# A change to a kernel

A Trainium2 kernel in Tile. Each change is traced through the code before it is run; then its result is given, and at the end why.

## The inputs

From the reference program:

~~~python
kernel_name = 'mk_adaln_d1_jaxref_r8_b2aa2c'
~~~

The reference program's inputs, by name, type and shape:

~~~text
L0_attn_x: float32 [32, 256, 128]
L0_attn_W_qkv: float32 [3072, 128]
L0_attn_b_qkv: float32 [3072]
L0_attn_W_o: float32 [128, 1024]
L0_attn_b_o: float32 [128]
L0_ffn_gate_weight: float32 [32, 128]
L0_ffn_gate_bias: float32 [32]
L0_ffn_w_gate: float32 [32, 128, 64]
L0_ffn_w_up: float32 [32, 128, 64]
L0_ffn_w_down: float32 [32, 64, 128]
L0_ffn_shared_w_gate: float32 [128, 64]
L0_ffn_shared_w_up: float32 [128, 64]
L0_ffn_shared_w_down: float32 [64, 128]
L0_ffn_anchor_w_gate: float32 [16, 128, 32]
L0_ffn_anchor_w_up: float32 [16, 128, 32]
L0_ffn_anchor_w_down: float32 [16, 32, 128]
L0_c: float32 [32, 128]
L0_wmod: float32 [128, 768]
~~~

## The kernel

This version passes the check below. Parts that the changes do not touch are left out, as marked.

~~~python
from contextlib import ExitStack
import concourse.bass as bass
import concourse.tile as tile
from concourse import mybir
from concourse._compat import with_exitstack
from concourse.masks import make_identity
F32 = mybir.dt.float32
U32 = mybir.dt.uint32
AF = mybir.ActivationFunctionType
ALU = mybir.AluOpType
AX = mybir.AxisListType
PSUM = bass.MemoryType.PSUM
DRAM = bass.MemoryType.DRAM
P = 128
B, S, D = 32, 256, 128
H, DH = 16, 64
E, EI = 32, 64
NG = 4
EPG = E // NG
TOPK = 6
L, LI = 16, 32
SI = 64
CH = 512
NT = CH // P
BPC = CH // S
BLK = 32
NCH = B * S // CH
NP = H // 2
NE = E * EI // P
NA = L * LI // P
LN_EPS = 1e-5
RMS_EPS = 1.1920929e-07
BIG = 1e30
FILL = 2e30
MARK = 3e30
LISTS = 2 * B * S // CH + NG - 1
EARLY = 6
FIRST = 2 * (EARLY + 1) - (NG - 1)
LEVELS = (6, 8, 10, 12, 14, 15)
SPAN = B * S + CH
GW = EPG + L // NG + 1
OWN = 16
ROW = D + (NG - 1) * GW + OWN
NOWHERE = 4.0 * B * S
MAXT = B * S // CH
# ... lines 46 to 69 left out
):
# ... lines 71 to 74 left out
    const = ctx.enter_context(tc.tile_pool(name="const", bufs=1))
    wpool = ctx.enter_context(tc.tile_pool(name="weights", bufs=1))
    keep = ctx.enter_context(tc.tile_pool(name="keep", bufs=1))
    dram = ctx.enter_context(tc.tile_pool(name="scratch", bufs=1, space=DRAM))
    xin = ctx.enter_context(tc.tile_pool(name="xin", bufs=4))
    nin = ctx.enter_context(tc.tile_pool(name="nin", bufs=1))
    ln = ctx.enter_context(tc.tile_pool(name="ln", bufs=1))
    small = ctx.enter_context(tc.tile_pool(name="small", bufs=2))
    rt = ctx.enter_context(tc.tile_pool(name="route", bufs=1))
    rowp = ctx.enter_context(tc.tile_pool(name="rows", bufs=3))
    until_experts = ctx.enter_context(ExitStack())
    early = until_experts.enter_context(tc.tile_pool(name="early", bufs=1))
    def load(name, shape, src, eng, pool=early):
        t = pool.tile(shape, F32, tag=name, name=name)
        eng.dma_start(out=t, in_=src)
        return t
    ct_sb = load("ct_sb", [P, B], c_t, nc.sync)
    x0 = xin.tile([P, NT, D], F32, tag="xt", name="xt_0")
    nc.sync.dma_start(out=x0, in_=x_v[0])
    wmod_sb = early.tile([P, 6 * D], F32, tag="wmod_sb", name="wmod_sb")
    nc.sync.dma_start(out=wmod_sb[:, 0 : 2 * D], in_=wmod[:, 0 : 2 * D])
    bqk_sb = load("bqk_sb", [P, 2, NP], b_qk.rearrange("c p t -> p c t"), nc.scalar)
    wqkv_sb = early.tile([P, 3, H * DH], F32, tag="wqkv_sb", name="wqkv_sb")
    def load_qkv(c0, c1, f0, f1, eng):
        eng.dma_start(
            out=wqkv_sb[:, c0:c1, f0:f1],
            in_=w_qkv[c0:c1, :, f0:f1].rearrange("c m f -> m c f"),
        )
# ... lines 103 to 105 left out
    bo_sb = load("bo_sb", [B, D], b_o.partition_broadcast(B), nc.sync)
    bv_sb = load("bv_sb", [P, H * DH], b_v.partition_broadcast(P), nc.sync)
    load_qkv(0, 2, 2 * P, H * DH, nc.sync)
    load_qkv(2, 3, CH, H * DH, nc.sync)
    wo_sb = load("wo_sb", [P, NP, D], w_o.rearrange("(t p) m -> p t m", p=P), nc.sync)
    gw_sb = load("gw_sb", [P, E], gate_w, nc.sync, wpool)
    x1_in = xin.tile([P, NT, D], F32, tag="xt", name="xt_1")
    nc.sync.dma_start(out=x1_in, in_=x_v[1])
    gb_sb = load("gb_sb", [P, E], gate_b.partition_broadcast(P), nc.sync, wpool)
    wd_sb = wpool.tile([P, NE, D], F32, tag="wd_sb", name="wd_sb")
    ad_sb = wpool.tile([P, NA, D], F32, tag="ad_sb", name="ad_sb")
    sg_sb = wpool.tile([P, SI], F32, tag="sg_sb", name="sg_sb")
    su_sb = wpool.tile([P, SI], F32, tag="su_sb", name="su_sb")
    sd_sb = wpool.tile([P, D], F32, tag="sd_sb", name="sd_sb")
# ... lines 120 to 129 left out
            )
        nc.sync.dma_start(out=sg_sb, in_=sh_gate)
        nc.sync.dma_start(out=su_sb, in_=sh_up)
        for h in range(P // SI):
            nc.sync.dma_start(out=sd_sb[h * SI : (h + 1) * SI], in_=sh_down)
    ident = const.tile([P, P], F32, tag="ident", name="ident")
    make_identity(nc, ident)
    mask = const.tile([P, 3, P], F32, tag="mask", name="mask")
    nc.gpsimd.memset(mask, 0.0)
    for blk in (0, 2):
        nc.gpsimd.affine_select(
            out=mask[:, blk, :],
            in_=mask[:, blk, :],
            compare_op=ALU.is_ge,
            fill=BIG,
            base=0,
            pattern=[[1, P]],
            channel_multiplier=-1,
        )
    mask = mask.rearrange("p a b -> p (a b)")
    before = const.tile([P, NG, NG], F32, tag="before", name="before")
    nc.gpsimd.memset(before, 0.0)
    for g in range(1, NG):
        nc.gpsimd.memset(before[:, g, 0:g], 1.0)
    mhalf = const.tile([P, NT], F32, tag="mhalf", name="mhalf")
    nc.gpsimd.memset(mhalf, -0.5)
    behind = const.tile([P, P], F32, tag="behind", name="behind")
    nc.gpsimd.memset(behind, 0.0)
    nc.gpsimd.affine_select(
        out=behind, in_=behind, compare_op=ALU.is_ge, fill=1.0, base=0,
        pattern=[[-1, P]], channel_multiplier=1,
    )
    ones = const.tile([P, P], F32, tag="ones", name="ones")
    nc.gpsimd.memset(ones, 1.0)
    first = const.tile([P, 1], F32, tag="first", name="first")
    nc.gpsimd.memset(first, 0.0)
    nc.gpsimd.memset(first[0:1], 1.0)
    row_of = const.tile([P, NT], F32, tag="row_of", name="row_of")
    nc.gpsimd.iota(
        row_of, pattern=[[1, NT]], base=B * S, channel_multiplier=NT,
        allow_small_or_imprecise_dtypes=True,
    )
    tile_no = const.tile([P, LISTS, 1], F32, tag="tile_no", name="tile_no")
    nc.gpsimd.iota(
        tile_no, pattern=[[1, LISTS], [0, 1]], base=0, channel_multiplier=0,
        allow_small_or_imprecise_dtypes=True,
    )
    fulls = const.tile([P, 1, MAXT + 1], F32, tag="fulls", name="fulls")
    nc.gpsimd.iota(
        fulls, pattern=[[0, 1], [CH, MAXT + 1]], base=0, channel_multiplier=0,
        allow_small_or_imprecise_dtypes=True,
    )
    origin = const.tile([P, NG], F32, tag="origin", name="origin")
    nc.gpsimd.iota(
        origin, pattern=[[SPAN, NG]], base=0, channel_multiplier=0,
        allow_small_or_imprecise_dtypes=True,
    )
    rows_d = dram.tile([NG * SPAN + CH, ROW], F32, tag="rows_d", name="rows_d")
    blank = early.tile([P, NT, ROW], F32, tag="blank", name="blank")
# ... lines 189 to 191 left out
    BLANKS = (NG * SPAN + CH) // CH
    def write_blank(i):
        nc.sync.dma_start(
            out=rows_d[i * CH : (i + 1) * CH].rearrange("(p i) f -> p i f", i=NT), in_=blank
        )
    negbq = const.tile([P, NP], F32, tag="negbq", name="negbq")
    mod_dram = dram.tile([B, 6, D], F32, tag="mod_dram", name="mod_dram")
    gate_dram = dram.tile([B, D], F32, tag="gate_dram", name="gate_dram")
    nt_pool = until_experts.enter_context(tc.tile_pool(name="n_t", bufs=2))
    n_0 = nt_pool.tile([P, CH], F32, tag="n_t", name="n_t_0")
    with tc.tile_pool(name="mod", bufs=1) as mp, tc.tile_pool(
        name="mod_ps", bufs=1, space=PSUM
    ) as mps:
        TPB = NT // BPC
        silb = mp.tile([P, BPC, P], F32, tag="silb", name="silb")
        nc.scalar.activation(silb, ct_sb[:, 0:BPC].unsqueeze(2).to_broadcast([P, BPC, P]), AF.Silu)
        sil = mp.tile([P, B], F32, tag="sil", name="sil")
        nc.scalar.activation(sil, ct_sb, AF.Silu)
        ex0 = mp.tile([P, 1], F32, tag="ex0", name="ex0")
        nc.scalar.activation(ex0, first, AF.Exp)
        pmb = mps.tile([P, BPC, 2, D], F32, tag="pmb", name="pmb")
        for b in range(BPC):
            nc.tensor.matmul(
                pmb[:, b].rearrange("p j d -> p (j d)"), silb[:, b, :], wmod_sb[:, 0 : 2 * D],
                start=True, stop=True,
            )
        pm = mps.tile([B, 2, 4, D], F32, tag="pm", name="pm")
        for n in range(2):
            nc.tensor.matmul(
                pm[:, n, 0:3].rearrange("b j d -> b (j d)"), sil,
                wmod_sb[:, 3 * n * D : 3 * (n + 1) * D], start=True, stop=True,
            )
        st0 = mp.tile([P, NT, 6], F32, tag="st0", name="st0")
        mv0 = mp.tile([P, NT, 2], F32, tag="mv0", name="mv0")
# ... lines 226 to 229 left out
        r0, nm0, ss0, rr0 = (
            mp.tile([P, NT], F32, tag=k, name=k) for k in ("r0", "nm0", "ss0", "rr0")
# ... lines 232 to 235 left out
        h0 = mp.tile([P, NT, D], F32, tag="h0", name="h0")
        pt0 = mps.tile([P, CH], F32, tag="pt0", name="pt0")
        for b in range(BPC):
            part = slice(b * TPB, (b + 1) * TPB)
            for i in range(NT)[part]:
                nc.vector.tensor_scalar(
# ... lines 242 to 249 left out
            for i in range(NT)[part]:
                sq0 = mp.tile([P, D], F32, tag="sq0", name=f"sq0_{i}")
# ... lines 252 to 254 left out
        mod = mp.tile([B, 7, D], F32, tag="mod", name="mod_sb")
        nc.vector.tensor_copy(mod[:, 0:3:2, :], pm[:, :, 0, :])
        nc.vector.tensor_scalar_add(mod[:, 1:4:2, :], pm[:, :, 1, :], 1.0)
        g, sgn = (mp.tile([B, 2, D], F32, tag=k, name=k) for k in ("g", "sgn"))
# ... lines 259 to 268 left out
        for i in range(NT):
            nc.vector.tensor_scalar_mul(h0[:, i, :], h0[:, i, :], rr0[:, i : i + 1])
            nc.tensor.transpose(pt0[:, i * P : (i + 1) * P], h0[:, i, :], ident)
        nc.scalar.copy(n_0, pt0)
        nc.vector.tensor_scalar_mul(negbq, bqk_sb[:, 0, :], -1.0)
    x1_all, h2_all = [], []
    for c in range(NCH):
        x1_all.append(keep.tile([P, NT, D], F32, tag=f"x1_{c}", name=f"x1_{c}"))
        h2_all.append(keep.tile([P, CH], F32, tag=f"h2_{c}", name=f"h2_{c}"))
    NS = NCH * NP
    LAG = 2
    HALF = NP // 2
    kept = const.tile([P, len(LEVELS), NG], F32, tag="kept", name="kept")
    with ExitStack() as actx:
        qk = until_experts.enter_context(tc.tile_pool(name="qk", bufs=3))
        vp = until_experts.enter_context(tc.tile_pool(name="v", bufs=2))
        st = until_experts.enter_context(tc.tile_pool(name="st", bufs=LAG + 2))
        vsp = until_experts.enter_context(tc.tile_pool(name="vs", bufs=2))
        zp = until_experts.enter_context(tc.tile_pool(name="z", bufs=2))
        hdp = actx.enter_context(tc.tile_pool(name="hd", bufs=2, space=DRAM))
        sp = until_experts.enter_context(tc.tile_pool(name="s", bufs=4 * (LAG + 1)))
        ps_sc = actx.enter_context(tc.tile_pool(name="ps_sc", bufs=4, space=PSUM))
        ps_mm = actx.enter_context(tc.tile_pool(name="ps_mm", bufs=2, space=PSUM))
        ps_av = actx.enter_context(tc.tile_pool(name="ps_av", bufs=1, space=PSUM))
        ps_wo = actx.enter_context(tc.tile_pool(name="ps_wo", bufs=1, space=PSUM))
        chunk = [{} for _ in range(NCH)]
        chunk[0].update(x=x0, n=n_0)
        chunk[1].update(x=x1_in)
        step_of = {}
        def by_batch(row):
            return row.unsqueeze(2).to_broadcast([P, BPC, TPB, D])
        def tokens(t):
            return t.rearrange("p (b i) d -> p b i d", b=BPC)
        def rsqrt(src, eps, name):
            e = small.tile([P, NT], F32, tag="rs_in", name=f"{name}_in")
            nc.gpsimd.tensor_scalar_add(e, src, eps)
            r = small.tile([P, NT], F32, tag="rs_out", name=f"{name}_out")
            nc.gpsimd.tensor_tensor(r, e, mhalf, ALU.pow)
            return r
        def moments(src, name):
            stats = small.tile([P, NT, 6], F32, tag="stats", name=f"{name}_stats")
            for i in range(NT):
                nc.vector.bn_stats(stats[:, i, :], src[:, i, :])
            return stats
        def aggregate(stats, name):
            mv = small.tile([P, NT, 2], F32, tag="mv", name=f"{name}_mv")
            for i in range(NT):
                nc.vector.bn_aggr(mv[:, i, :], stats[:, i, :])
            return mv
        def normalized(src, mv, name):
            r = rsqrt(mv[:, :, 1], LN_EPS, name)
            nm = small.tile([P, NT], F32, tag="nm", name=f"{name}_nm")
            nc.gpsimd.tensor_tensor(nm, mv[:, :, 0], r, ALU.mult)
            nc.gpsimd.tensor_scalar_mul(nm, nm, -1.0)
            xh = ln.tile([P, NT, D], F32, tag=f"xh{name[:3]}", name=f"{name}_xh")
            for i in range(NT):
                nc.gpsimd.tensor_scalar(
                    xh[:, i, :], src[:, i, :], r[:, i : i + 1], nm[:, i : i + 1],
                    ALU.mult, ALU.add,
                )
            return xh
        def modulated(dst, h, mb):
            for out_, op, j in ((h, ALU.mult, 1), (dst, ALU.add, 0)):
                for b in range(BPC):
                    part = slice(b * TPB, (b + 1) * TPB)
                    nc.gpsimd.tensor_tensor(
                        out_[:, part, :], h[:, part, :],
                        mb[:, b, j, :].unsqueeze(1).to_broadcast([P, TPB, D]), op,
                    )
        def load_blocks(dst, rows):
            return [
                nc.sync.dma_start(
                    out=dst[b * BLK : (b + 1) * BLK],
                    in_=rows[:, b * BLK : (b + 1) * BLK].rearrange("(x c) r -> c x r", c=BLK),
                )
                for b in range(P // BLK)
            ]
        def through_dram(src, tag, name):
            hd = hdp.tile([CH, D], F32, tag="hd", name=f"hd_{name}")
            nc.sync.dma_start(out=hd.rearrange("(i p) d -> p i d", p=P), in_=src)
            hb = ln.tile([P, CH // BLK, BLK], F32, tag=tag, name=f"hb_{name}")
            load_blocks(hb, hd)
            return hb.rearrange("p x r -> p (x r)")
        def batch_rows(c, first_row, tag):
            mb = nin.tile([P, BPC, 2, D], F32, tag=tag, name=f"{tag}_{c}")
            nc.sync.dma_start(
                out=mb,
                in_=mod_dram[c * BPC : (c + 1) * BPC, first_row : first_row + 2]
                .partition_broadcast(P),
            )
            return mb
        def load_x(c):
            xt = xin.tile([P, NT, D], F32, tag="xt", name=f"xt_{c}")
            nc.sync.dma_start(out=xt, in_=x_v[c])
            chunk[c].update(x=xt)
        def load_mod1(c):
            chunk[c]["mb"] = batch_rows(c, 0, "mb")
        def norm1_moments(c):
            chunk[c]["st1"] = moments(chunk[c]["x"], f"ln1_{c}")
        def norm1_aggregate(c):
            chunk[c]["mv1"] = aggregate(chunk[c].pop("st1"), f"ln1_{c}")
        def norm1_normalize(c):
            chunk[c]["h"] = normalized(chunk[c]["x"], chunk[c].pop("mv1"), f"ln1_{c}")
        def norm1_modulate(c):
            modulated(chunk[c]["h"], chunk[c]["h"], chunk[c].pop("mb"))
        def norm1_squares(c, half):
            if half == 0:
                chunk[c]["ss"] = small.tile([P, NT], F32, tag="ss", name=f"ss_{c}")
            for i in range(half * NT // 2, (half + 1) * NT // 2):
                sq = ln.tile([P, D], F32, tag="sq", name=f"sq_{c}_{i}")
                nc.scalar.activation(
                    sq, chunk[c]["h"][:, i, :], AF.Square, accum_out=chunk[c]["ss"][:, i : i + 1]
                )
        def norm1_scale(c):
            h = chunk[c]["h"]
            ms = small.tile([P, NT], F32, tag="ms", name=f"ms_{c}")
            nc.gpsimd.tensor_scalar_mul(ms, chunk[c].pop("ss"), 1.0 / D)
            r = rsqrt(ms, RMS_EPS, f"rms_{c}")
            for i in range(NT):
                nc.gpsimd.tensor_scalar_mul(h[:, i, :], h[:, i, :], r[:, i : i + 1])
        def norm1_turn(c):
            n_t = nt_pool.tile([P, CH], F32, tag="n_t", name=f"n_t_{c}")
            nc.vector.transpose(n_t, chunk[c].pop("hb"))
            chunk[c]["n"] = n_t
        def norm1_send(c):
            chunk[c]["hb"] = through_dram(chunk[c].pop("h"), "xhln1", f"ln1_{c}")
        def in_halves(ps, a, b, start=True, stop=True):
            for h in range(2):
                r = slice(h * DH, (h + 1) * DH)
                nc.tensor.matmul(ps[r], a[:, r], b, start=start, stop=stop)
        def values(h2, i):
            c, j = divmod(h2, 2)
            if i == 0:
                step_of["v", h2] = vp.tile([P, NT, CH], F32, tag="vt", name=f"v_{c}_{j}")
            pv = ps_mm.tile([P, CH], F32, tag="mm", name=f"pv_{c}_{j}_{i}")
            in_halves(
                pv, chunk[c]["n"][:, i * P : (i + 1) * P], wqkv_sb[:, 2, j * CH : (j + 1) * CH]
            )
            return lambda: nc.vector.tensor_add(
                step_of["v", h2][:, i, :], pv, bv_sb[:, j * CH : (j + 1) * CH]
            )
        def query_product(s):
            c, t = divmod(s, NP)
            pq = ps_mm.tile([P, CH], F32, tag="mm", name=f"pq_{s}")
            in_halves(pq, wqkv_sb[:, 0, t * P : (t + 1) * P], chunk[c]["n"])
            q = qk.tile([P, CH], F32, tag="q", name=f"q_{s}")
            step_of["q", s] = q
            return lambda: nc.vector.tensor_scalar(
                q, pq, -1.0, negbq[:, t : t + 1], ALU.mult, ALU.add
            )
        def key_product(s):
            c, t = divmod(s, NP)
            pk = ps_mm.tile([P, CH], F32, tag="mm", name=f"pk_{s}")
            in_halves(pk, wqkv_sb[:, 1, t * P : (t + 1) * P], chunk[c]["n"])
            k = qk.tile([P, CH], F32, tag="k", name=f"k_{s}")
            step_of["k", s] = k
            return lambda: nc.scalar.activation(
                k, pk, AF.Identity, bias=bqk_sb[:, 1, t : t + 1]
            )
        def score_products(s):
            q, k = step_of.pop(("q", s)), step_of.pop(("k", s))
            ps = []
            for b in range(BPC):
                o = b * S
                pb = [
                    ps_sc.tile([P, CH], F32, tag="sc", name=f"psc_{s}_{b}_{h}")
                    for h in range(2)
                ]
                for kb in range(2):
                    cols = slice(0, 2 * P) if kb == 0 else slice(2 * P, 3 * P)
                    for h in range(2):
                        r = slice(h * DH, (h + 1) * DH)
                        nc.tensor.matmul(
                            pb[h][:, cols],
                            k[r, o + kb * P : o + (kb + 1) * P],
                            q[r, o + kb * P : o + S],
                            start=True,
                            stop=True,
                        )
                ps.append(pb)
            step_of["ps", s] = ps
            step_of["spare"] = ps[1][1][:, 3 * P :]
            step_of["e", s] = [[None, None] for _ in range(BPC)]
            step_of["mn", s] = st.tile([P, BPC, 2, 2], F32, tag="mn", name=f"mn_{s}")
            step_of["sm", s] = st.tile([P, BPC, 2, 2], F32, tag="sm", name=f"sm_{s}")
        def lowest(s, b, h):
            ps, mn = step_of["ps", s][b][h], step_of["mn", s]
            e = sp.tile([P, 3 * P], F32, tag="e", name=f"e_{s}_{b}_{h}")
            step_of["e", s][b][h] = e
            for kb in range(2):
                cols = slice(0, 2 * P) if kb == 0 else slice(2 * P, 3 * P)
                nc.vector.tensor_tensor_reduce(
                    e[:, cols], ps[:, cols], mask[:, cols], 1.0, 3e38,
                    ALU.add, ALU.min, mn[:, b, kb, h : h + 1],
                )
        def exponential(s, b, h):
            e, mn, sm = step_of["e", s][b][h], step_of["mn", s], step_of["sm", s]
            for kb in range(2):
                cols = slice(0, 2 * P) if kb == 0 else slice(2 * P, 3 * P)
                nc.scalar.activation(
                    e[:, cols], e[:, cols], AF.Exp, bias=mn[:, b, kb, h : h + 1], scale=-1.0,
                    accum_out=sm[:, b, kb, h : h + 1],
                )
        def inverse_sums(s):
            sm = step_of.pop(("sm", s))
            rc = st.tile([P, BPC, 2, 2], F32, tag="rc", name=f"rc_{s}")
            nc.vector.reciprocal(
                rc.rearrange("p b k h -> p (b k h)"), sm.rearrange("p b k h -> p (b k h)")
            )
            step_of["rc", s] = rc
        def scaled_values(s):
            c, t = divmod(s, NP)
            vt, rc = step_of["v", s // HALF], step_of.pop(("rc", s))
            vs = vsp.tile([P, BPC * 2, 2, DH], F32, tag="vs", name=f"vs_{s}")
            col = (t % HALF) * P
            for b in range(BPC):
                nc.gpsimd.tensor_tensor(
                    vs[:, 2 * b : 2 * b + 2],
                    vt[:, 2 * b : 2 * b + 2, col : col + P].rearrange(
                        "p k (h d) -> p k h d", h=2
                    ),
                    rc[:, b].unsqueeze(3).to_broadcast([P, 2, 2, DH]),
                    ALU.mult,
                )
            step_of["vs", s] = vs
        def weighted_sums(s):
            vs, es = step_of.pop(("vs", s)), step_of.pop(("e", s))
            pav = ps_av.tile([P, CH], F32, tag="av", name=f"pav_{s}")
            for b in range(BPC):
                o = b * S
                for kb in range(2):
                    for h in range(2):
                        e = es[b][h]
                        nc.tensor.matmul(
                            pav[h * DH : (h + 1) * DH, o + kb * P : o + S],
                            vs[:, 2 * b + kb, h, :],
                            e[:, 0 : 2 * P] if kb == 0 else e[:, 2 * P : 3 * P],
                            start=kb == 0,
                            stop=kb == 1,
                        )
            step_of["pav", s] = pav
        def heads_out(s):
            z = zp.tile([P, CH], F32, tag="z", name=f"z_{s}")
            nc.scalar.copy(z, step_of.pop(("pav", s)))
            step_of["z", s] = z
        def project(s):
            c, t = divmod(s, NP)
            if t == 0:
                chunk[c]["po"] = ps_wo.tile([P, NT, D], F32, tag="po", name=f"po_{c}")
            z = step_of.pop(("z", s))
            for i in range(NT):
                in_halves(
                    chunk[c]["po"][:, i, :], z[:, i * P : (i + 1) * P], wo_sb[:, t, :],
                    start=t == 0 and i == 0, stop=t == NP - 1 and i == NT - 1,
                )
        def load_mods(c):
            chunk[c]["mg"] = batch_rows(c, 4, "mg")
            chunk[c]["mb2"] = batch_rows(c, 2, "mb2")
        def rest_bias(c):
            x = tokens(chunk[c]["x"])
            for b in range(BPC):
                nc.gpsimd.tensor_tensor(
                    x[:, b], x[:, b], by_batch(chunk[c]["mg"][:, :, 1, :])[:, b], ALU.add
                )
        def rest_gate(c):
            o_t = ln.tile([P, NT, D], F32, tag="o_t", name=f"o_t_{c}")
            mg = chunk[c].pop("mg")
            for b in range(BPC):
                nc.vector.tensor_tensor(
                    tokens(o_t)[:, b], tokens(chunk[c]["po"])[:, b],
                    by_batch(mg[:, :, 0, :])[:, b], ALU.mult,
                )
            chunk[c]["o_t"] = o_t
        def rest_sum(c):
            nc.vector.tensor_add(x1_all[c], chunk[c].pop("x"), chunk[c].pop("o_t"))
        def norm2_moments(c):
            chunk[c]["st2"] = moments(x1_all[c], f"ln2_{c}")
        def norm2_aggregate(c):
            chunk[c]["mv2"] = aggregate(chunk[c].pop("st2"), f"ln2_{c}")
        def norm2_normalize(c):
            chunk[c]["xh"] = normalized(x1_all[c], chunk[c].pop("mv2"), f"ln2_{c}")
        def norm2_modulate(c):
            rows = rowp.tile([P, NT, ROW], F32, tag="rows", name=f"rows_{c}")
            nc.gpsimd.memset(rows[:, :, D + NG * GW :], 0.0)
            modulated(rows[:, :, 0:D], chunk[c].pop("xh"), chunk[c].pop("mb2"))
            chunk[c]["rows"] = rows
        def norm2_turn(c):
            nc.vector.transpose(h2_all[c], chunk[c].pop("hb2"))
        def norm2_send(c):
            chunk[c]["hb2"] = through_dram(chunk[c]["rows"][:, :, 0:D], "xhln2", f"ln2_{c}")
        def t_(shape, tag, c, dt=F32):
            return rt.tile([P, *shape], dt, tag=tag, name=f"{tag}_{c}")
        def spare(name):
            if "spare" in step_of:
                return step_of["spare"]
            return ps_sc.tile([P, P], F32, tag="sc", name=name)
        def route_logits(c):
            h2 = h2_all[c]
            pl = spare(f"pl_{c}").rearrange("p (i e) -> p i e", e=E)
            for i in range(NT):
                in_halves(pl[:, i, :], h2[:, i * P : (i + 1) * P], gw_sb)
            th = t_([NT, E], "th", c)
            nc.scalar.activation(th, pl, AF.Tanh, scale=0.5)
            chunk[c]["th"] = th
        def route_sigmoid(c):
            sig = t_([NT, E], "sig", c)
            nc.vector.tensor_scalar(sig, chunk[c].pop("th"), 0.5, 0.5, ALU.mult, ALU.add)
            chunk[c]["sig"] = sig
        def route_pairs(c):
            sc = t_([NT, E], "scb", c)
            nc.vector.tensor_add(sc, chunk[c]["sig"], gb_sb.unsqueeze(1).to_broadcast([P, NT, E]))
            scg = sc.rearrange("p t (g e) -> p (t g) e", g=NG)
            n = EPG // 2
            hi, lo = t_([NT * NG, n], "hi0", c), t_([NT * NG, n], "lo0", c)
            nc.vector.tensor_tensor(hi, scg[:, :, 0:n], scg[:, :, n:], ALU.max)
            nc.vector.tensor_tensor(lo, scg[:, :, 0:n], scg[:, :, n:], ALU.min)
            chunk[c].update(scg=scg, hi=hi, lo=lo)
        def route_merge(c, n):
            hi, lo = chunk[c]["hi"], chunk[c]["lo"]
            hi2, lo2 = t_([NT * NG, n], f"hi{n}", c), t_([NT * NG, n], f"lo{n}", c)
            mid = t_([NT * NG, n], f"mid{n}", c)
            nc.vector.tensor_tensor(hi2, hi[:, :, 0:n], hi[:, :, n:], ALU.max)
            nc.vector.tensor_tensor(mid, hi[:, :, 0:n], hi[:, :, n:], ALU.min)
            nc.vector.tensor_tensor(lo2, lo[:, :, 0:n], lo[:, :, n:], ALU.max)
            nc.vector.tensor_tensor(lo2, lo2, mid, ALU.max)
            chunk[c].update(hi=hi2, lo=lo2)
# ... lines 595 to 629 left out
        def new_counts(c):
            counts[c] = rt.tile([P, NT + 1, NG], F32, tag="cnt", name=f"cnt_{c}", bufs=2)
            return counts[c]
        def route_counts(c):
            cnt, gm = counts[c], chunk[c]["gm"]
            for i in range(NT):
                nc.gpsimd.tensor_tensor(cnt[:, i + 1, :], cnt[:, i, :], gm[:, i, :], ALU.add)
        def route_ranks(c):
            cnt, gm = counts.pop(c), chunk[c]["gm"]
            pr = spare(f"pr_{c}")[:, 0 : (NT + 1) * NG].rearrange("p (i g) -> p i g", g=NG)
            in_halves(
                pr.rearrange("p i g -> p (i g)"), ones, cnt.rearrange("p i g -> p (i g)"),
                stop=False,
            )
            in_halves(
                pr[:, 0:NT, :].rearrange("p i g -> p (i g)"), behind,
                gm.rearrange("p i g -> p (i g)"), start=False,
            )
            at = t_([NT + 1, NG], "at", c)
# ... lines 649 to 656 left out
        def route_place(c):
# ... lines 658 to 665 left out
            ix = rt.tile([P, 2, NT], U32, tag="ix", name=f"ix_{c}", bufs=2)
# ... lines 667 to 669 left out
            )
            to = t_([NT], "to", c)
            nc.gpsimd.tensor_scalar_add(to, row_of, float(c * CH))
            nc.vector.scalar_tensor_tensor(
                chunk[c]["rows"][:, :, D : D + NG * GW].rearrange("p i (g w) -> p i g w", w=GW)[:, :, :, GW - 1],
                at, -float(B * S), to.unsqueeze(2).to_broadcast([P, NT, NG]), ALU.mult, ALU.add,
            )
            chunk[c]["ix"] = ix
        def route_top(c):
            mk = chunk[c]["mk"]
            m8, m6, m1 = (t_([NT, 8], tag, c) for tag in ("m8", "m6", "m1"))
            nc.gpsimd.memset(m6, FILL)
            nc.gpsimd.memset(m1, FILL)
            for i in range(NT):
                nc.vector.max(m8[:, i, :], mk[:, i, 0:E])
            nc.vector.tensor_copy(m6[:, :, 0:TOPK], m8[:, :, 0:TOPK])
            nc.vector.tensor_copy(m1[:, :, 0:1], m8[:, :, 0:1])
            chunk[c].update(m6=m6, m1=m1)
        def route_marks(c, n):
            mk, m = chunk[c]["mk"], chunk[c].pop(f"m{n}")
            w = t_([NT, E + 8], f"w{n}", c)
            for i in range(NT):
                nc.vector.match_replace(
                    out=w[:, i, :], in_to_replace=m[:, i, :], in_values=mk[:, i, :],
                    imm_value=MARK,
                )
            chunk[c][f"w{n}"] = w
# ... lines 697 to 712 left out
        def route_write(c):
            w, ws, one = (chunk[c].pop(k) for k in ("w", "ws", "one"))
            meta = chunk[c]["rows"][:, :, D : D + NG * GW].rearrange("p i (g w) -> p i g w", w=GW)
            nc.gpsimd.tensor_tensor(
                meta[:, :, :, 0:EPG], w.rearrange("p i (g e) -> p i g e", g=NG),
                ws.unsqueeze(2).unsqueeze(3).to_broadcast([P, NT, NG, EPG]), ALU.mult,
            )
            pair = one.rearrange("p t (g l e) -> p t g l e", g=NG, e=2)
            nc.gpsimd.tensor_tensor(
                meta[:, :, :, EPG : GW - 1], pair[:, :, :, :, 0], pair[:, :, :, :, 1], ALU.add
            )
# ... lines 724 to 741 left out
        TOP, PROD, MID, END = range(4)
# ... lines 743 to 785 left out
        def k_(shape, tag, dt=F32):
            return const.tile([P, *shape], dt, tag=tag, name=tag)
        def i_(tag, pattern, base=0):
            t = k_([n for _, n in pattern], tag)
            nc.gpsimd.iota(
                t, pattern=pattern, base=base, channel_multiplier=0,
                allow_small_or_imprecise_dtypes=True,
            )
            return t
        full, taken = k_([1, NG], "full"), k_([1, NG], "taken")
        opened = k_([len(LEVELS), NG], "opened")
        def wide(tag, name, n, k):
            t = rt.tile([P, (LISTS - FIRST) * len(LEVELS) * NG], F32, tag=f"seg_{tag}", name=name)
            return t[:, 0 : n * k].rearrange("p (n k) -> p n k", k=k)
        def count_tiles(out_, counts_, at_least):
            n = counts_.shape[1]
            cmp = wide("in", f"cmp_{at_least}", n * NG, MAXT)
            bound = fulls[:, :, 1:] if at_least else fulls[:, :, 0:MAXT]
            nc.vector.tensor_tensor(
                cmp, counts_.rearrange("p l g -> p (l g)").unsqueeze(2)
                .to_broadcast([P, n * NG, MAXT]),
                bound.to_broadcast([P, n * NG, MAXT]), ALU.is_ge if at_least else ALU.is_gt,
            )
            nc.vector.tensor_reduce(out_.rearrange("p l g -> p (l g)"), cmp, AX.X, ALU.add)
        def sums_before(n_tiles, name):
            K = n_tiles.shape[1]
            ends = [rt.tile([P, 1, 32], F32, tag=f"ends{i}", name=f"{name}_{i}") for i in range(2)]
# ... lines 813 to 821 left out
            nc.vector.tensor_sub(begin[:, 0, 0:K], ends[0][:, 0, 0:K], n_tiles)
            return begin[:, :, 0:K], ends[0][:, :, 0:K]
        class Tiles:
            def __init__(self, n, segments, name):
                self.n, self.K, self.name = n, segments, name
                self.count, self.row = k_([segments], f"{name}_n"), k_([segments], f"{name}_r")
                self.where = k_([2, n], f"{name}_where")
                self.table = k_([2, n], f"{name}_table", U32)
            def steps(self):
                n, K, name = self.n, self.K, self.name
                box = {}
                def a():
                    box["begin"], box["end"] = sums_before(self.count, name)
                def b():
                    begin, end = box["begin"], box["end"]
                    no = tile_no[:, 0:n, :].to_broadcast([P, n, K])
                    box["in"] = wide("in", f"{name}_in", n, K)
                    box["ge"] = wide("ge", f"{name}_ge", n, K)
                    nc.vector.tensor_tensor(box["in"], no, begin.to_broadcast([P, n, K]), ALU.is_ge)
                    nc.vector.tensor_tensor(box["ge"], no, end.to_broadcast([P, n, K]), ALU.is_ge)
                def c():
                    nc.vector.tensor_sub(box["in"], box["in"], box["ge"])
                    nc.vector.scalar_tensor_tensor(
                        box["begin"][:, 0, :], box["begin"][:, 0, :], -float(CH), self.row,
                        ALU.mult, ALU.add,
                    )
                def d():
                    nc.vector.tensor_tensor(
                        box["ge"], box["in"], box["begin"].to_broadcast([P, n, K]), ALU.mult
                    )
                    nc.vector.tensor_reduce(self.where[:, 1, :], box["ge"], AX.X, ALU.add)
                def e():
                    nc.vector.tensor_tensor(
                        box["ge"].rearrange("p n (l g) -> p n l g", g=NG),
                        box["in"].rearrange("p n (l g) -> p n l g", g=NG),
                        tile_no[:, 0:NG, 0].unsqueeze(1).unsqueeze(2)
                        .to_broadcast([P, n, K // NG, NG]),
                        ALU.mult,
                    )
                    nc.vector.tensor_reduce(self.where[:, 0, :], box["ge"], AX.X, ALU.add)
                def f():
# ... lines 863 to 865 left out
                    past = rt.tile([P, n], F32, tag="seg_past", name=f"{name}_past")
# ... lines 867 to 869 left out
                    blank_ = rt.tile([P, n], F32, tag="seg_blank", name=f"{name}_blank")
# ... lines 871 to 875 left out
                def g():
                    nc.vector.tensor_copy(self.table, self.where)
                return [a, b, c, d, e, f, g]
        first_tiles = Tiles(FIRST, NG, "ft")
        other_tiles = Tiles(LISTS - FIRST, len(LEVELS) * NG, "ot")
        def open_first():
            count_tiles(full, kept[:, 0:1, :], True)
            nc.vector.tensor_copy(first_tiles.count, full[:, 0, :])
            nc.vector.tensor_copy(first_tiles.row, origin)
        def count_taken():
            begin, _ = sums_before(full[:, 0, :], "tk")
            nc.vector.tensor_scalar(
                taken, begin, -1.0, float(FIRST), ALU.mult, ALU.add
            )
            nc.vector.tensor_scalar_max(taken, taken, 0.0)
            nc.vector.tensor_tensor(taken, taken, full, ALU.min)
        def open_others():
            count_tiles(opened, kept, False)
            n = other_tiles.count.rearrange("p (l g) -> p l g", g=NG)
            r = other_tiles.row.rearrange("p (l g) -> p l g", g=NG)
            nc.vector.tensor_sub(n[:, 0:1], opened[:, 0:1], taken)
            nc.vector.tensor_sub(n[:, 1:], opened[:, 1:], opened[:, 0:-1])
            nc.vector.tensor_copy(r[:, 0:1], taken)
            nc.vector.tensor_copy(r[:, 1:], opened[:, 0:-1])
            nc.vector.scalar_tensor_tensor(
                r, r, float(CH), origin.unsqueeze(1).to_broadcast([P, len(LEVELS), NG]),
                ALU.mult, ALU.add,
            )
        portions = {}
        soon = {-6: 0, -5: 0, -4: 0, -3: 0, -2: 1, -1: 1, 0: 2, 1: 2}
        for c in range(NCH):
            for at, where, portion in table[0 if c else NORM1 :]:
                if c == 1 and portion is load_x:
                    continue
# ... lines 910 to 912 left out
        def deal(s, where):
            for w, portion, c in portions.get(s, []):
                if w == where:
                    portion(c)
# ... lines 917 to 920 left out
        for at in range(min(portions), 0):
            for where in range(4):
                deal(at, where)
        query_product(0)()
        key_product(0)()
        for i in range(NT):
            values(0, i)()
        query_product(1)()
        key_product(1)()
        blanks = list(range(BLANKS))
        for s in range(NS + LAG + 1):
            if s == NP + 1:
                late_loads()
            ahead = s + 2 < NS
            deal(s, TOP)
            if s < NS:
                score_products(s)
                for h in range(2):
                    lowest(s, 0, h)
# ... lines 940 to 968 left out
        rwp = actx.enter_context(tc.tile_pool(name="rw", bufs=4, reuse_waits="tile"))
        wp = actx.enter_context(tc.tile_pool(name="gw", bufs=3, reuse_waits="tile"))
        mp = actx.enter_context(tc.tile_pool(name="meta", bufs=3, reuse_waits="tile"))
        bcp = actx.enter_context(tc.tile_pool(name="bc", bufs=3, reuse_waits="tile"))
        yp = actx.enter_context(tc.tile_pool(name="y", bufs=3, reuse_waits="tile"))
        share = actx.enter_context(tc.tile_pool(name="share", bufs=6, reuse_waits="tile"))
        fin = actx.enter_context(tc.tile_pool(name="fin", bufs=4, reuse_waits="tile"))
        hid = actx.enter_context(tc.tile_pool(name="hid", bufs=3, reuse_waits="tile"))
        cwd = actx.enter_context(tc.tile_pool(name="cwd", bufs=3, space=DRAM))
        y_d = dram.tile([2 * B * S, D], F32, tag="y_d", name="y_d")
        KU = EPG * EI // P
        PAIRS = NCH // 2 - 1
        S_ = [{} for _ in range(NCH)]
        T = [{} for _ in range(LISTS)]
        for j in range(LISTS):
            T[j]["of"] = (first_tiles, j) if j < FIRST else (other_tiles, j - FIRST)
        def fetch_rows(j):
            t = T[j]
# ... lines 987 to 989 left out
            t["rw"] = rwp.tile([P, NT, OWN], F32, tag="rw", name=f"rw_{j}")
            t["rh"] = rwp.tile([P, CH // BLK, BLK], F32, tag="rh", name=f"rh_{j}")
            rows = rows_d[bass.ds(r, CH), :]
            got = [
                nc.sync.dma_start(
# ... lines 995 to 998 left out
                ),
                *load_blocks(t["rh"], rows),
            ]
            if j < FIRST:
                for d in got:
                    tc.declare_no_dep(
                        d.ins, group="late rows", reason="this tile holds rows of earlier chunks"
                    )
                    tc.add_to_no_dep_group("first tiles", d.ins)
        def fetch_weights(j):
            t = T[j]
            g = t.pop("g_sp")
            for key, src, srca in (("wg", w_gate, an_gate), ("wu", w_up, an_up)):
                raw = wp.tile([P, KU * P + P], F32, tag=f"{key}r", name=f"{key}r_{j}")
                nc.sync.dma_start(
                    out=raw[:, 0 : KU * P], in_=src[:, bass.ds(g * (KU * P), KU * P)]
                )
                nc.sync.dma_start(out=raw[:, KU * P :], in_=srca[:, bass.ds(g * P, P)])
                t[key] = raw
        def split_weights(j, key):
            t = T[j]
            raw = t[key]
            w = wp.tile([P, KU + 1, P], F32, tag=key, name=f"{key}_{j}", bufs=2)
# ... lines 1022 to 1030 left out
        def weights_turn(j):
            t = T[j]
            rw = t.pop("rw")
            t["ix"] = mp.tile([P, NT], U32, tag="ix", name=f"iy_{j}", bufs=5)
            nc.vector.tensor_copy(t["ix"], rw[:, :, GW - 1])
            pc = ps_mm.tile([NT * OWN, P], F32, tag="mm", name=f"pc_{j}")
            nc.tensor.transpose(pc, rw.rearrange("p i w -> p (i w)"), ident)
            cwt = mp.tile([NT * OWN, P], F32, tag="cwt", name=f"cwt_{j}", bufs=2)
            nc.scalar.copy(cwt, pc)
            cd = cwd.tile([OWN, CH], F32, tag="cd", name=f"cd_{j}")
            nc.sync.dma_start(out=cd.rearrange("w (i p) -> i w p", p=P), in_=cwt)
            t["cd"] = cd
        def weights_spread(j):
            t = T[j]
            cd = t.pop("cd")
            bt = bcp.tile([P, 2, CH], F32, tag="bt", name=f"bt_{j}")
            for n, part in enumerate((cd[0:EPG], cd[EPG : GW - 1])):
                of = part.shape[0]
                nc.sync.dma_start(
                    out=bt[:, n, :], in_=part.unsqueeze(0).to_broadcast([P // of, of, CH])
                )
            t["bt"] = bt
        def rows_turn(j):
            t = T[j]
            t["h"] = mp.tile([P, CH], F32, tag="h", name=f"h_{j}", bufs=2)
            nc.vector.transpose(t["h"], t.pop("rh").rearrange("p x r -> p (x r)"))
        def up(j, k, part):
            t = T[j]
            cols = slice(part.start * P, part.stop * P)
            pg, pu = (
                ps_sc.tile([P, CH], F32, tag="sc", name=f"{n}_{j}_{k}") for n in ("pg", "pu")
            )
            for ps, key in ((pg, "wg"), (pu, "wu")):
                nc.tensor.matmul(
                    ps[:, cols], t[key][k], t["h"][:, cols], start=True, stop=True
                )
            a = hid.tile([P, CH], F32, tag="a", name=f"a_{j}_{k}_{part.start}")
            nc.scalar.activation(a[:, cols], pg[:, cols], AF.Silu)
            nc.vector.tensor_mul(a[:, cols], a[:, cols], pu[:, cols])
            nc.vector.tensor_mul(a[:, cols], a[:, cols], t["bt"][:, k // KU, cols])
            return a
        def down(j, k, part, a):
            t = T[j]
            of, n = t["of"]
            if k == 0 and part.start == 0:
                t["g"] = nc.tensor.value_load(
                    of.table[0:1, 0, n : n + 1], min_val=0, max_val=NG - 1
                )
            if k == 0:
                t["py"] = (
                    ps_av.tile([P, NT, D], F32, tag="av", name=f"py_{j}_{part.start}")
                    if (j + (part.start == NT // 2)) % 2
                    else ps_wo.tile([P, NT, D], F32, tag="po", name=f"py_{j}_{part.start}")
                )
            w = (
                wd_sb.rearrange("p k d -> p (k d)")[:, bass.ds(t["g"] * (KU * D) + k * D, D)]
                if k < KU
                else ad_sb.rearrange("p k d -> p (k d)")[:, bass.ds(t["g"] * D, D)]
            )
            for i in range(NT)[part]:
                nc.tensor.matmul(
                    t["py"][:, i, :], a[:, i * P : (i + 1) * P], w,
                    start=k == 0 and i == part.start, stop=k == KU and i == part.stop - 1,
                )
        def send(j, part):
            t = T[j]
            y = yp.tile([P, NT, D], F32, tag="y", name=f"y_{j}_{part.start}")
            nc.scalar.copy(y[:, part], t["py"][:, part])
            ix = t["ix"]
            for i in range(NT)[part]:
                sent = nc.gpsimd.indirect_dma_start(
# ... lines 1102 to 1104 left out
                    in_offset=None,
                    bounds_check=2 * B * S - 1,
                    oob_is_err=False,
                )
                tc.declare_no_dep(sent.ins, group="y", reason="each row is written once")
                tc.declare_no_dep(sent.ins, group="read y", reason="those tokens are complete")
                tc.add_to_no_dep_group("y", sent.ins)
        def shared_up(n):
            cs = 2 * n, 2 * n + 1
            pg, pu = (ps_sc.tile([P, CH], F32, tag="sc", name=f"{k}_{n}") for k in ("sg", "su"))
            for ps, w in ((pg, sg_sb), (pu, su_sb)):
                for h, c in enumerate(cs):
                    nc.tensor.matmul(
                        ps[h * SI : (h + 1) * SI], w, h2_all[c], start=True, stop=True
                    )
            a = hid.tile([P, CH], F32, tag="a", name=f"sa_{n}")
            nc.scalar.activation(a, pg, AF.Silu)
            nc.vector.tensor_mul(a, a, pu)
            return n, a
        def shared_down(n, a, banks):
            cs = 2 * n, 2 * n + 1
            py = [
                p.tile([P, NT, D], F32, tag=tag, name=f"sy_{c}")
                for c, (p, tag) in zip(cs, banks)
            ]
            for i in range(NT):
                for h in range(2):
                    nc.tensor.matmul(
                        py[h][:, i, :],
                        a[h * SI : (h + 1) * SI, i * P : (i + 1) * P],
                        sd_sb[h * SI : (h + 1) * SI],
                        start=True,
                        stop=True,
                    )
            for h, c in enumerate(cs):
# ... lines 1140 to 1144 left out
                o = h2_all[c].rearrange("p (i d) -> p i d", d=D)
                for b in range(BPC):
                    nc.vector.tensor_tensor(
                        tokens(o)[:, b], tokens(py[h])[:, b], by_batch(S_[c]["gate"])[:, b],
# ... lines 1149 to 1151 left out
        def pass_load(c, queue=nc.sync):
            t = S_[c]
            t["s"] = [
                share.tile([P, NT, D], F32, tag="s", name=f"s{k}_{c}") for k in range(2)
# ... lines 1156 to 1164 left out
        def load_gate(c):
            S_[c]["gate"] = fin.tile([P, BPC, D], F32, tag="gate", name=f"gate_{c}")
            nc.sync.dma_start(
                out=S_[c]["gate"],
                in_=gate_dram[c * BPC : (c + 1) * BPC].partition_broadcast(P),
            )
        def pass_sum(c):
            s0, s1 = S_[c]["s"]
            nc.vector.tensor_add(s0, s0, s1)
            if c < 2 * PAIRS:
                nc.vector.tensor_add(s0, s0, h2_all[c].rearrange("p (i d) -> p i d", d=D))
            for b in range(BPC):
                (nc.gpsimd if c < started_late else nc.vector).tensor_tensor(
                    tokens(s0)[:, b], tokens(s0)[:, b], by_batch(S_[c]["gate"])[:, b], ALU.mult
                )
        def pass_rest(c, b):
            s0, s1 = (tokens(s)[:, b] for s in S_[c]["s"])
            part = slice(b * TPB, (b + 1) * TPB)
            nc.vector.tensor_add(s0, s0, s1)
            nc.vector.tensor_tensor(s0, s0, by_batch(S_[c]["gate"])[:, b], ALU.mult)
            nc.vector.tensor_add(s0, s0, x1_all[c][:, part])
            nc.sync.dma_start(out=out_v[c][:, part], in_=s0)
        def pass_out(c):
            s0 = S_[c]["s"][0]
            nc.vector.tensor_add(s0, s0, x1_all[c])
            nc.sync.dma_start(out=out_v[c], in_=s0)
# ... lines 1191 to 1225 left out
        for j in range(LISTS):
            bounds = (0, NT) if j < LISTS - 1 else (0, NT // 2, NT - 1, NT)
            parts = [slice(*p) for p in zip(bounds, bounds[1:])]
            for k, part in ((k, part) for part in parts for k in range(KU + 1)):
                a = up(j, k, part)
# ... lines 1231 to 1249 left out
                if step <= last:
                    half = (j * (KU + 1) + k) % 2
                    for where in ((TOP, PROD), (MID, END))[half]:
                        deal(step, where)
                    step += half
                elif late:
                    late.pop(0)()
                if (j, k) in due:
                    due.pop((j, k))()
                if k == 4 and started < NCH and complete[started] <= j:
                    if started == NCH - 2:
                        load_gate(NCH - 1)
                    pass_load(started)
                    at = ((j + 2, 0), (j + 2, 4)) if j < LISTS - 2 else ((j + 1, 2), (j + 1, 4))
                    due[at[0]] = lambda c=started: pass_sum(c)
                    due[at[1]] = lambda c=started: pass_out(c)
# ... lines 1266 to 1276 left out
def kernel(**inputs):
# ... lines 1278 to 1282 left out
    def get(name):
        return _np.asarray(inputs["L0_" + name])
# ... lines 1285 to 1308 left out
    for name, a in host.items():
        a = _np.ascontiguousarray(a)
        arrays[f"in_{name}_dram"] = a
        args.append(
            nc.dram_tensor(
# ... lines 1314 to 1316 left out
    args.append(nc.dram_tensor("out_0_dram", (B * S, D), F32, kind="ExternalOutput").ap())
# ... lines 1318 to 1322 left out
~~~

## The check

Each version is built for the chip and then run in the instruction-level simulator with its race detector on. The run must end, and the outputs must be finite and agree with the reference within bounds. A version can fail by a data race, a semaphore race, a deadlock, NaN or inf, wrong values, a read of memory that it has not written, or a refusal by the build. The simulator fills memory that was never written with NaN and refuses most reads of bytes that still belong to an earlier tile. Tile gives a tile its slot at its first write; tiles of one tag take their slots in the order in which the code first writes them, while other ready work may be reordered; a deadlock over slots is found when the kernel is built. The race detector takes semaphore waits and drains, with what follows from them, as order. Queue order serves between TensorE's matmuls and transposes, except in the row-tile case below; on another engine it does not order a compute instruction's write after an earlier compute instruction's read, whatever the distance. It also counts as data races, when nothing orders them, two engines on one PSUM bank and 32-partition quadrant, reads included; two matmuls from different row tiles of one tiling mode into one bank and quadrant; and two Pool instructions in which different Q7 cores both read or both write the same 16 partitions, the cores being counted from each operand's start partition. A wait on an engine's compute instruction covers its earlier compute instructions. Most reads of SBUF or PSUM bytes last written under another tensor's name are refused, padding included.

## Change 1, to the kernel above

~~~diff
--- before.py
+++ after.py
@@ -136,13 +136,13 @@
     make_identity(nc, ident)
     mask = const.tile([P, 3, P], F32, tag="mask", name="mask")
     nc.gpsimd.memset(mask, 0.0)
-    for blk in (0, 2):
+    for blk, rows, base in ((0, slice(0, P), 0), (2, slice(0, DH), -DH), (2, slice(DH, P), 0)):
         nc.gpsimd.affine_select(
-            out=mask[:, blk, :],
-            in_=mask[:, blk, :],
+            out=mask[rows, blk, :],
+            in_=mask[rows, blk, :],
             compare_op=ALU.is_ge,
             fill=BIG,
-            base=0,
+            base=base,
             pattern=[[1, P]],
             channel_multiplier=-1,
         )
@@ -287,10 +287,18 @@
         zp = until_experts.enter_context(tc.tile_pool(name="z", bufs=2))
         hdp = actx.enter_context(tc.tile_pool(name="hd", bufs=2, space=DRAM))
         sp = until_experts.enter_context(tc.tile_pool(name="s", bufs=4 * (LAG + 1)))
-        ps_sc = actx.enter_context(tc.tile_pool(name="ps_sc", bufs=4, space=PSUM))
+        ps_sc = actx.enter_context(tc.tile_pool(name="ps_sc", bufs=1, space=PSUM))
         ps_mm = actx.enter_context(tc.tile_pool(name="ps_mm", bufs=2, space=PSUM))
         ps_av = actx.enter_context(tc.tile_pool(name="ps_av", bufs=1, space=PSUM))
         ps_wo = actx.enter_context(tc.tile_pool(name="ps_wo", bufs=1, space=PSUM))
+        turns = [0]
+        def score_bank(name, shape=(P, CH)):
+            turns[0] += 1
+            return ps_sc.tile(list(shape), F32, tag=f"sc{turns[0] % 4}", name=name)
+        score_banks = [[score_bank(f"psc_{b}_{h}") for h in range(2)] for b in range(BPC)]
+        for b in range(BPC):
+            for h in range(2):
+                nc.vector.memset(score_banks[b][h], 0.0)
         chunk = [{} for _ in range(NCH)]
         chunk[0].update(x=x0, n=n_0)
         chunk[1].update(x=x1_in)
@@ -392,17 +400,19 @@
             chunk[c]["n"] = n_t
         def norm1_send(c):
             chunk[c]["hb"] = through_dram(chunk[c].pop("h"), "xhln1", f"ln1_{c}")
-        def in_halves(ps, a, b, start=True, stop=True):
+        def in_halves(ps, a, b, start=True, stop=True, exchanged=False):
             for h in range(2):
                 r = slice(h * DH, (h + 1) * DH)
-                nc.tensor.matmul(ps[r], a[:, r], b, start=start, stop=stop)
+                to = slice((1 - h) * DH, (2 - h) * DH) if exchanged else r
+                nc.tensor.matmul(ps[to], a[:, r], b, start=start, stop=stop)
         def values(h2, i):
             c, j = divmod(h2, 2)
             if i == 0:
                 step_of["v", h2] = vp.tile([P, NT, CH], F32, tag="vt", name=f"v_{c}_{j}")
             pv = ps_mm.tile([P, CH], F32, tag="mm", name=f"pv_{c}_{j}_{i}")
             in_halves(
-                pv, chunk[c]["n"][:, i * P : (i + 1) * P], wqkv_sb[:, 2, j * CH : (j + 1) * CH]
+                pv, chunk[c]["n"][:, i * P : (i + 1) * P], wqkv_sb[:, 2, j * CH : (j + 1) * CH],
+                exchanged=i % 2 == 1,
             )
             return lambda: nc.vector.tensor_add(
                 step_of["v", h2][:, i, :], pv, bv_sb[:, j * CH : (j + 1) * CH]
@@ -430,18 +440,18 @@
             ps = []
             for b in range(BPC):
                 o = b * S
-                pb = [
-                    ps_sc.tile([P, CH], F32, tag="sc", name=f"psc_{s}_{b}_{h}")
-                    for h in range(2)
-                ]
-                for kb in range(2):
-                    cols = slice(0, 2 * P) if kb == 0 else slice(2 * P, 3 * P)
+                pb = score_banks[b]
+                for n in range(S // DH):
+                    half = (0, 1, 1, 0)[n]
                     for h in range(2):
                         r = slice(h * DH, (h + 1) * DH)
                         nc.tensor.matmul(
-                            pb[h][:, cols],
-                            k[r, o + kb * P : o + (kb + 1) * P],
-                            q[r, o + kb * P : o + S],
+                            pb[h][
+                                half * DH : (half + 1) * DH,
+                                n // 2 * P + n * DH : n // 2 * P + S,
+                            ],
+                            k[r, o + n * DH : o + (n + 1) * DH],
+                            q[r, o + n * DH : o + S],
                             start=True,
                             stop=True,
                         )
@@ -561,7 +571,7 @@
         def spare(name):
             if "spare" in step_of:
                 return step_of["spare"]
-            return ps_sc.tile([P, P], F32, tag="sc", name=name)
+            return score_bank(name, (P, P))
         def route_logits(c):
             h2 = h2_all[c]
             pl = spare(f"pl_{c}").rearrange("p (i e) -> p i e", e=E)
@@ -1058,7 +1068,7 @@
             t = T[j]
             cols = slice(part.start * P, part.stop * P)
             pg, pu = (
-                ps_sc.tile([P, CH], F32, tag="sc", name=f"{n}_{j}_{k}") for n in ("pg", "pu")
+                score_bank(f"{n}_{j}_{k}") for n in ("pg", "pu")
             )
             for ps, key in ((pg, "wg"), (pu, "wu")):
                 nc.tensor.matmul(
@@ -1111,7 +1121,7 @@
                 tc.add_to_no_dep_group("y", sent.ins)
         def shared_up(n):
             cs = 2 * n, 2 * n + 1
-            pg, pu = (ps_sc.tile([P, CH], F32, tag="sc", name=f"{k}_{n}") for k in ("sg", "su"))
+            pg, pu = (score_bank(f"{k}_{n}") for k in ("sg", "su"))
             for ps, w in ((pg, sg_sb), (pu, su_sb)):
                 for h, c in enumerate(cs):
                     nc.tensor.matmul(
~~~

### Trace

1. The diff, hunk by hunk.
- Mask: block 2 is now built by two `affine_select` calls on Pool, on partitions 0:64 (base -64) and 64:128 (base 0). Block 0 is as before.
- Pools: `ps_sc` goes to `bufs=1` with four tags `sc0..sc3`. Four lasting tiles `score_banks[b][h]` are zeroed by VectorE.
- `in_halves`: a new flag `exchanged` swaps the output partition halves.
- `values`: `exchanged` for odd `i`, which touches `pv` (tag `mm`) and `vt`.
- `score_products`: four 64-key matmuls per head into the lasting banks, with new partitions and columns.
- `spare`, `up`, `shared_up`: tiles come from `score_bank`, with rotating tags.

2. PSUM space. BPC = 512/256 = 2, so four score tiles of [128, 512] fp32, one bank each. Tags in creation order: (0,0) sc1, (0,1) sc2, (1,0) sc3, (1,1) sc0. Total 4 + 2 (`mm`) + 1 (`av`) + 1 (`po`) = 8 banks, which fits. The `mod_ps` pool is closed before this block, so the memsets write banks whose earlier tiles are released first. The memset is an fp32 VectorE write into PSUM, which is legal.

3. Score layout, with o = b*256, S // DH = 4, column start `n // 2 * P + n * DH`, end `n // 2 * P + S`:
- n=0: partitions 0:64, columns 0:256, keys 0:64, queries 0:256.
- n=1: partitions 64:128, columns 64:256, keys 64:128, queries 64:256.
- n=2: partitions 64:128, columns 256:384, keys 128:192, queries 128:256.
- n=3: partitions 0:64, columns 320:384, keys 192:256, queries 192:256.
Widths 256, 192, 128, 64 match the `q` slices. Never written by a matmul: partitions 64:128 × columns 0:64, and partitions 0:64 × columns 256:320. `lowest` reads columns 0:384 on all partitions, so it reads these. The memset covers the whole tile under the same name `psc_b_h`, which lives through all steps, so the read finds 0.0 rather than unwritten bytes.

4. Do the start flags spoil anything? Every score matmul has `start=True, stop=True`. The Trainium skill, PSUM page, states that such a matmul clears the written-bits over its bank and quadrants but leaves the data. So n=2 clears the bits of n=1's columns without touching their values, and the zeros survive. The spare region is columns 384:512 of bank (1,1). `pl` uses single matmuls. `pr` accumulates two `in_halves` calls back to back inside `route_ranks`, and TensorE runs matmuls in program order with writers of one tile kept in code order, so no score matmul falls between them.

5. Mask. The predicate is base − p + j ≥ 0, else fill BIG. Block 0: p=70, j=10 gives −60, masked; this covers partitions 64:128 × columns 0:64 wholly. Block 2 has column j = query 128+j. Partitions 0:64 hold key 192+p, needing j ≥ 64+p: −64 − p + j ≥ 0 is that, and masks j < 64 wholly. Partitions 64:128 hold key 128+(p−64), needing j ≥ p − 64. With base 0 this is right if the channel index counts from the operand's start partition, and wrong if it is absolute. An instruction carries a start address and a channel count, and the check itself counts cores from each operand's start partition, which points to the relative reading; the Trainium skill does not say. If absolute, key 128 would need j ≥ 64, and key 191 (p=127) would keep only j=127: finite but wrong values. Each row keeps at least one open column under the relative reading (p=63: j=127), so the sums stay positive.

6. Race among the Pool mask instructions? Different Q7 cores that both read or both write the same 16 partitions count, when nothing orders them. The memset covers partitions 0:128 from start 0, so partitions 64:80 belong to core 4. The third `affine_select` starts at 64, so the same partitions count as core 0. Both write them. But the select reads `mask[64:128, 2]`, which the memset wrote; Tile guards that dependency with a semaphore wait on Pool, and a wait covers earlier instructions. The first select writes block 0 on partitions 64:128 with cores 4–7, the third writes block 2 there with cores 0–3, in different bytes of one tile. The detector counts partitions here, not bytes, so whether the two are ordered decides this. If the third only waits on the memset, selects one and three are unordered by bytes. Dependencies are tracked per tile history, and the second select sits between; the printed code has a similar offset in `nc.sync` only, so this remains an open risk. Neighbouring Pool memsets (`before`, `mhalf`) touch other tiles, but the same partitions.

7. Values. For i odd (the second key block of a batch), `exchanged` sends tokens 0:64 of the tile (keys 128:192) to partitions 64:128 and keys 192:256 to partitions 0:64. That matches n=2 and n=3. `bv_sb` is broadcast over partitions, so the swap leaves the bias right. `rc[:, b]` at kb=1 is per partition in the same swapped order, and `weighted_sums` contracts over partitions with `vs[:, 2*b+kb]` against `e[:, 2P:3P]`, so the order cancels. The column tile follows the output start partition, 64 or 0, both legal.

8. Row tiles. Head h uses `k[r]`, `q[r]` at partitions 0 or 64, and writes its own bank `pb[h]`, so each bank's score writes come from one row tile. Bank (1,1) also gets the spare matmuls with K=128, M=64, a different tiling mode from the 64×64 score tiles, so the row-tile rule does not join them.

9. Cross-engine order on the lasting banks. Step s+1's matmuls overwrite what `lowest(s)` read on VectorE; being one tile, Tile adds the write-after-read wait, and serializes same-bank pairs of two engines, including ScalarE's read `nc.scalar.activation(th, pl, AF.Tanh, ...)` against VectorE's reads of columns 0:384. `step_of["spare"]` is now always the same view of (1,1).

10. Slots in the expert phase. `up` takes two consecutive tags per call: if nothing else took a turn first, turns 5, 6 would give sc1, sc2; then sc3, sc0. With `bufs=1`, a tile needs its tag's previous holder released. The lasting banks are released after their last access. sc0 is held by (1,1), the spare. The expert loop still deals routing portions (`deal(step, where)` while `step <= last`). If `"spare"` stayed in `step_of`, a later call of `score_bank` would need sc0 while later `route_logits` matmuls still use it: a deadlock. The lines between the loops (940–968) are left out. The fallback branch in `spare` exists for the case where the key is removed, and the fallback tile now takes one tag in rotation, read within its own portion. Each `pg`/`pu` is read inside `up`, so every tag's previous holder is finished by instructions earlier in code order; no cycle shows in the printed lines. Whether `ps_sc` is the same pool in the second phase is also left out; `score_bank` reads the name at call time.

11. Weighing. No fault is certain on the printed lines. Possible ones, in order met: the Q7 core rule on the select starting at partition 64, then the channel origin of that select. The riskiest new PSUM access is the read of never-multiplied corners in `lowest`, closed by `nc.vector.memset(score_banks[b][h], 0.0)` and the mask. The forecast is a pass, with a data race on the mask as the likeliest alternative.

Verdict before the run: it passes the check (chance of passing: 62 in 100).

### Result

The version passed the check.

## Why change 1 passed

A near version read memory that it had not written, or went out of bounds:

~~~text
RuntimeError: Attempt to read data for psum tensor psc_0_0_0_381 (id: 16) accessed memory that's potentially conflicting with
  - clear_0_373 (line 936, id: 12)
~~~

From that version to this one:

~~~diff
--- before.py
+++ after.py
@@ -288,8 +288,16 @@
         hdp = actx.enter_context(tc.tile_pool(name="hd", bufs=2, space=DRAM))
         sp = until_experts.enter_context(tc.tile_pool(name="s", bufs=4 * (LAG + 1)))
-        ps_sc = actx.enter_context(tc.tile_pool(name="ps_sc", bufs=4, space=PSUM))
+        ps_sc = actx.enter_context(tc.tile_pool(name="ps_sc", bufs=1, space=PSUM))
         ps_mm = actx.enter_context(tc.tile_pool(name="ps_mm", bufs=2, space=PSUM))
         ps_av = actx.enter_context(tc.tile_pool(name="ps_av", bufs=1, space=PSUM))
         ps_wo = actx.enter_context(tc.tile_pool(name="ps_wo", bufs=1, space=PSUM))
+        turns = [0]
+        def score_bank(name, shape=(P, CH)):
+            turns[0] += 1
+            return ps_sc.tile(list(shape), F32, tag=f"sc{turns[0] % 4}", name=name)
+        score_banks = [[score_bank(f"psc_{b}_{h}") for h in range(2)] for b in range(BPC)]
+        for b in range(BPC):
+            for h in range(2):
+                nc.vector.memset(score_banks[b][h], 0.0)
         chunk = [{} for _ in range(NCH)]
         chunk[0].update(x=x0, n=n_0)
@@ -433,8 +441,5 @@
             for b in range(BPC):
                 o = b * S
-                pb = [
-                    ps_sc.tile([P, CH], F32, tag="sc", name=f"psc_{s}_{b}_{h}")
-                    for h in range(2)
-                ]
+                pb = score_banks[b]
                 for n in range(S // DH):
                     half = (0, 1, 1, 0)[n]
@@ -567,5 +572,5 @@
             if "spare" in step_of:
                 return step_of["spare"]
-            return ps_sc.tile([P, P], F32, tag="sc", name=name)
+            return score_bank(name, (P, P))
         def route_logits(c):
             h2 = h2_all[c]
@@ -933,6 +938,4 @@
         query_product(1)()
         key_product(1)()
-        for n in range(2 * BPC):
-            nc.vector.memset(ps_sc.tile([P, CH], F32, tag="sc", name=f"clear_{n}"), 0.0)
         blanks = list(range(BLANKS))
         for s in range(NS + LAG + 1):
@@ -1066,5 +1069,5 @@
             cols = slice(part.start * P, part.stop * P)
             pg, pu = (
-                ps_sc.tile([P, CH], F32, tag="sc", name=f"{n}_{j}_{k}") for n in ("pg", "pu")
+                score_bank(f"{n}_{j}_{k}") for n in ("pg", "pu")
             )
             for ps, key in ((pg, "wg"), (pu, "wu")):
@@ -1119,5 +1122,5 @@
         def shared_up(n):
             cs = 2 * n, 2 * n + 1
-            pg, pu = (ps_sc.tile([P, CH], F32, tag="sc", name=f"{k}_{n}") for k in ("sg", "su"))
+            pg, pu = (score_bank(f"{k}_{n}") for k in ("sg", "su"))
             for ps, w in ((pg, sg_sb), (pu, su_sb)):
                 for h, c in enumerate(cs):
~~~

The risk lies in what the new score matmuls leave out. With `half = (0, 1, 1, 0)[n]` and columns from `n // 2 * P + n * DH`, n=1 writes columns 64:256 of partitions 64:128 and n=3 writes columns 320:384 of partitions 0:64. Two 64 × 64 corners get no matmul: partitions 64:128 × columns 0:64 and partitions 0:64 × columns 256:320. `lowest` still reads `ps[:, cols]` over columns 0:384 on all partitions.

The rule comes from the check and the message: most reads of bytes last written under another tensor's name are refused, and this one was. The near version zeroed tiles named `clear_{n}`, then took new tiles `psc_{s}_{b}_{h}` of tag `sc`. The corners of `psc_0_0_0_381` still belonged to `clear_0_373`. The message names no instruction; the reader is likely the first `tensor_tensor_reduce` in `lowest`.

Here `nc.vector.memset(score_banks[b][h], 0.0)` writes the very tile that `pb = score_banks[b]` reuses at every step. The zeros last, because the Trainium skill, "PSUM — Partial Sum Buffer", states that a starting matmul clears written-bits and leaves data. `mask` adds `BIG` over both corners.

Before the change no zeroing was needed: the two matmuls per head filled columns 0:384 on all 128 partitions. Neither version was run on a chip.

The trace in hindsight. Step 3 decided it: it found both unwritten corners and the memset under the same name.

Step 6 is false in "a similar offset in `nc.sync` only": the matmul operands `k[r, ...]`, `q[r, ...]` and `ps[r]` also start at partition 64.

Step 5 guessed that the channel index counts from the operand's start partition; the agreeing values confirm it in the simulator, and the chip was not run. Step 6's doubt is settled for the detector: no race among the `mask` selects was reported, and the run does not show why. Step 10 rested on left-out lines, both for `"spare"` leaving `step_of` and for "turns 5, 6"; the build found no deadlock over slots.

To carry over. When score matmuls are narrowed to skip masked blocks while the reader keeps the full rectangle, list the skipped partitions and columns and find the write that covers them under the name of the tile being read. Zeroing an earlier tile of the same tag does not count for the check.
